# A change to a kernel

A Trainium2 kernel in raw Bass. Each change is traced through the code before it is run; then its result is given, and at the end why.

## The inputs

From the reference program:

~~~python
kernel_name = 'mk_conv_attn_hybrid_d2_conv_nhwc256_r4_418cd7'
~~~

The reference program's inputs, by name, type and shape:

~~~text
x: float32 [32, 56, 56, 64]
L0_conv_kernel: float32 [3, 3, 64, 64]
L1_attn_Wk: float32 [64, 64]
L1_attn_bk: float32 [64]
L1_attn_Wq: float32 [64, 64]
L1_attn_bq: float32 [64]
L1_attn_Wv: float32 [64, 64]
L1_attn_bv: float32 [64]
L1_attn_Wr: float32 [64, 64]
L1_attn_br: float32 [64]
L1_ffn_Wg: float32 [64, 8]
L1_ffn_bg: float32 [8]
L1_ffn_W1: float32 [8, 64, 256]
L1_ffn_b1: float32 [8, 256]
L1_ffn_W2: float32 [8, 256, 64]
L1_ffn_b2: float32 [8, 64]
~~~

## The kernel

This version passes the check below. Parts that the changes do not touch are left out, as marked.

~~~python
from contextlib import ExitStack
import concourse.bass as bass
from concourse import mybir
F32 = mybir.dt.float32
I32 = mybir.dt.int32
U32 = mybir.dt.uint32
ALU = mybir.AluOpType
ACT = mybir.ActivationFunctionType
AX = mybir.AxisListType
IMAGES, HW, C = 32, 56, 64
PAIRS = IMAGES // 2
TOKENS = HW * HW
# ... lines 13 to 15 left out
JB = J // NB
BL = JB * 64
ROWS = HW // NB
TQ, TR = 112, 28
LC = 112
# ... lines 21 to 26 left out
E, HID = 8, 256
# ... lines 28 to 31 left out
CLASSES = E * (E - 1) // 2
BLK = 512
BT = BLK // 128
RW = 132
COL_X, COL_W, COL_ID = C, 2 * C, 2 * C + 2
NOWHERE = 0xFFFFFF
OPENED = -(-2 * TOKENS // BLK)
NO_BLOCK = CLASSES + OPENED * PAIRS
FIRST_TURN = 5
PER_TURN = 12
HALF = BLK // 2
HALVES_MAX = ALL // HALF + CLASSES - 1
TURNS = PAIRS + 2
TAIL0 = PER_TURN * (TURNS - FIRST_TURN)
TAIL = -(-(HALVES_MAX - 2 * TAIL0) // 2)
# ... lines 47 to 50 left out
W2_AT = HID + 1
WW = W2_AT + 2 * (2 * C + 2)
UNIT = 128
assert SLOTS >= 2 * (TAIL0 + TAIL)
TAIL_RING, TAIL_W = 8, 6
assert PER_TURN % RING == 0
EARLY, QUEUED = 6, 2
def guaranteed(pairs):
    return -((CLASSES * (BLK - 1) - pairs * 2 * TOKENS) // BLK)
for turn_ in range(FIRST_TURN, TURNS):
    taken = PER_TURN * (turn_ - FIRST_TURN)
    assert guaranteed(turn_ - 2) >= taken + EARLY + LEAD
    assert guaranteed(turn_ - 1) >= taken + PER_TURN + LEAD
assert guaranteed(PAIRS - 1) >= TAIL0
ENDS, ENDED = PER_TURN - 2, PER_TURN - 1
GUESS = float(0x5f3759df - 0x400000 + 0x40000000)
SPAN = 160.56
BATCHES = tuple((b,) for b in range(NB))
CONV_BATCHES = tuple((b,) for b in range(CB))
GROUPS_OF_ROWS = tuple((i, k) for i in range(2) for k in range(NB))
# ... lines 71 to 220 stand in the diff
    steps = []
    for i in range(PER_TURN):
        for name, at in BLOCK_STEPS:
            if engine in at:
                steps.append((at[engine][i], len(steps), name, (i,), 0))
    for name, args, behind, at in STEPS:
        if engine in at:
            assert len(at[engine]) == len(args), name
# ... lines 229 to 233 left out
PRE_KINDS = ("tx", "gs", "cv", "yt", "k", "qv", "qb", "kt", "cx", "m", "out", "xg", "lg", "rt", "qt")
# ... lines 235 to 244 left out
assert all(max(behind for _, _, behind in PROGRAMS[e]) <= TURNS - PAIRS for e in PROGRAMS)
# ... lines 246 to 255 left out
def build_program(nc, x, conv, Wk, bk, Wq, bq, Wv, bv, Wr, br, Wg, bg, W1, b1, W2, b2, out):
    ctx = ExitStack()
    with ctx:
        def sb(name, shape, dt=F32):
            return ctx.enter_context(nc.sbuf_tensor(name, shape, dt))
        def sem(name):
            return ctx.enter_context(nc.semaphore(name))
        rows = nc.dram_tensor("rows", ((NO_BLOCK + 1) * BLK, RW), F32)
        w_of = nc.dram_tensor("w_of", (CLASSES * 128, WW), F32)
# ... lines 265 to 271 left out
        conv_y = sb("conv_y", [128, TOKENS])
# ... lines 273 to 295 left out
        queue = sb("queue", [2, SLOTS], I32)
# ... lines 297 to 302 left out
        y_sb = sb("y_sb", [128, 2, BLK])
        y_w = sb("y_w", [128, BT, 2, C])
        o_sb = sb("o_sb", [128, 2, BT, C])
        filler = sb("filler", [128, RW])
# ... lines 307 to 310 left out
        t_w1 = t_w[:, :, :, 0:W2_AT]
# ... lines 312 to 314 left out
        Wg2 = sb("Wg2", [128, 2, E])
        ident = sb("ident", [128, 128])
        before = sb("before", [128, 128])
# ... lines 318 to 324 left out
        bq_sb = sb("bq_sb", [LC, 128])
        mix_bv = sb("mix_bv", [128, 128])
        bkr = sb("bkr", [128, 3])
        bg_sb = sb("bg_sb", [128, E])
# ... lines 329 to 337 left out
        w1_raw = keys[:, 0:E * (HID + 1)].rearrange("p (e m) -> p e m", e=E)
        w2_raw = keys[:, 2056:2056 + E * (2 * C + 2)].rearrange("p (e m) -> p e m", e=E)
        w_raw = conv_y[:, 0:512].rearrange("p (w m) -> p w m", w=4)
        conv_raw = conv_y[:, 512:512 + 384].rearrange("p (w m) -> p w m", w=6)
        conv_abs = conv_y[:, 896:896 + 384].rearrange("p (w m) -> p w m", w=6)
        bv_mask = conv_y[:, 1280:1408]
        psum = ctx.enter_context(nc.psum_tensor("psum", [128, 8, 512], F32))
        HB0, PRE0, YB, TB = 0, 2, 6, 7
# ... lines 346 to 352 stand in the diff
                 "qmul_pool ctx_dve "
                 "xn_act loading gate_dve ids_pool gate_act sorting cleared first_cleared scattered0 scattered1 scattered2 scattered3 "
                 "scattered4 scattered5 scattered6 queue_end "
                 "rows_in0 rows_in1 rows_in2 rows_in3 rows_in4 rows_in5 "
# ... lines 357 to 360 left out
                 "t_w0 t_w1 t_w2 t_w3 t_w4 t_w5 t_w6 t_w7 t_x_full t_x_ready t_h_full t_h_ready t_y_half t_y_ready "
                 "t_o_full t_o_read t_o_step t_o_ready t_stored0 t_stored1")
# ... lines 363 to 418 left out
        def blocks_done(name, block, per=1, more=0):
# ... lines 420 to 450 left out
        def tail_done(name, k, per=1):
            return S[name], per * (k + 1)
        def tail_in(name, k, per):
            return S[f"{name}{k % TAIL_RING}"], per * (k // TAIL_RING + 1)
        def tail_stored(k):
            return S[f"t_stored{k % 2}"], 16 * BT * (k // 2 + 1)
        def turn_block(n):
            return (n - FIRST_TURN) * (PER_TURN // RING)
        block = ctx.enter_context(nc.Block())
        @block.sync
        def _(sp):
# ... lines 462 to 481 stand in the diff
                    load_tok(n)
                if name == "raw_free":
                    i, part = a
                    if i == 0 or not isinstance(n, int) or n + 1 < PAIRS:
# ... lines 486 to 491 stand in the diff
                else:
                    dst = rows[bass.ds(k * BLK, blocks * BLK), :]
                return dst.rearrange("(p t) w -> p t w", t=BT)
            def clear(k, cleared):
                sp.dma_start(block_rows(k, 1), block_rows(NO_BLOCK, 1)).then_inc(S[cleared], 16)
            def load_raw(n, i, part):
                src = xp[row(n), i]
                if not isinstance(n, int):
                    src = src.rearrange("o m -> (o m)")
                r = slice(16 * part, min(16 * part + 16, TR))
                body = src.rearrange("(q r c) -> q r c", q=TQ, r=TR)
                loaded = S[f"raw_loaded{i}{part}"]
                sp.dma_start(raw[0:TQ, r, 64:128], body[:, r]).then_inc(loaded, 16)
                sp.dma_start(raw[2:TQ, r, 0:64], body[0:TQ - 2, r]).then_inc(loaded, 16)
            def load_tok(n):
                src = xp[row(n)]
                if not isinstance(n, int):
                    src = src.rearrange("o i m -> (o i) m")
                src = src.rearrange("i (p j c) -> (i p) j c", p=64, c=C)
                sp.dma_start(x_tok[:, :, :], src).then_inc(S["x_loaded"], 16)
            def load_rows(k, count, tokens, w, rows_in, w_in):
                first = sp.value_load(queue[0:1, k:k + 1], min_val=0, max_val=NO_BLOCK * BLK)
                src = rows[bass.ds(first, count), :].rearrange("(p t) w -> p t w", t=count // 128)
                sp.dma_start(tokens, src).then_inc(rows_in, 16)
                of = sp.value_load(queue[1:2, k:k + 1], min_val=0, max_val=(CLASSES - 1) * UNIT)
                sp.dma_start(w, w_of[bass.ds(of, 128), :]).then_inc(w_in, 16)
            def load_block(q4, r):
                load_rows(2 * (q4 * RING + r), BLK, xb[:, r, :, :], wb[:, r, :], S[f"rows_in{r}"], S[f"w_in{r}"])
            def begin():
                sp.wait_ge(S["tables_stored"], 16 * TABLE_STORES)
# ... lines 522 to 525 left out
            def blk(name, q4, i, n, slot):
# ... lines 527 to 538 left out
                if not (isinstance(q4, int) and q4 == 0 and i < RING - LEAD):
                    sp.wait_ge(*ring_done("o_stored", block_at(q4, i + LEAD - RING), 2, 16 * BT))
# ... lines 541 to 552 left out
            def tail(k):
                if TAIL_W <= k + 4 < TAIL:
                    sp.wait_ge(*tail_done("t_y_ready", k + 4 - TAIL_W))
# ... lines 556 to 560 left out
            def end():
                sp.wait_ge(*ring_done("o_stored", LAST, 2, 16 * BT))
                sp.wait_ge(*ring_done("o_stored", block_at(LAST[0], LAST[1] - 1), 2, 16 * BT))
                sp.wait_ge(*tail_stored(TAIL - 2))
                sp.wait_ge(*tail_stored(TAIL - 1))
            turns("sp", sp, pre, blk, begin, last, tail, end)
        @block.gpsimd
        def _(pool):
            count = 0
            def const(ins):
                nonlocal count
                count += 1
                ins.then_inc(S["consts_pool"], 1)
                pool.wait_ge(S["consts_pool"], count)
# ... lines 575 to 606 left out
            def pre(n, name, *a):
                if name == "qn":
# ... lines 609 to 611 left out
                    pool.tensor_tensor(q, q, q_sum[:, b % 2, :].unsqueeze(2).to_broadcast(
                        [LC, CH * 16, GROUPS]), ALU.mult).then_inc(S["qmul_pool"], 1)
# ... lines 614 to 618 left out
                elif name == "sorted":
# ... lines 620 to 622 left out
                    pool.wait_ge(S["first_cleared"], 16 * (CLASSES + 1))
                    pool.wait_ge(*at("cleared", n, 16 * OPENED))
# ... lines 625 to 639 left out
            def tail(k):
                if k >= 3:
                    pool.wait_ge(*tail_done("t_o_ready", k - 3))
# ... lines 643 to 645 left out
            def blk(name, q4, i, n, slot):
                if name == "b_sc" and not (isinstance(q4, int) and q4 == 0 and i == 0):
                    scatter_out(*block_at(q4, i - 1))
# ... lines 649 to 693 stand in the diff
                    act.wait_ge(*at("centred_dve", n, k + 1))
                    act.wait_ge(*at("var_dve", n, k))
                    js = slice(JB * b, JB * b + JB)
                    act.activation(ln_sq[:, :, :], (xc if layer == 0 else xn2)[:, js, :], ACT.Square) \
                        .then_inc(S["ln_act"], 1)
                elif name == "norm":
                    act.wait_ge(*at("gn_dve", n, 19))
                    r = a[0]
                    for i in range(2):
                        scale, shift = gn[:, 14 + i:15 + i], gn[:, 16 + i:17 + i]
                        for h in ((slice(0, 128),) if r > 0 else (slice(64, 128), slice(0, 64))):
                            part = xpad[h, i, 14 * r + int(r == 0 and h.start == 0):14 * r + 14, 1:1 + HW]
                            ins = act.activation(part, part, ACT.Identity, bias=shift[h, :], scale=scale[h, :])
                    ins.then_inc(S["norm_act"], 1)
                elif name == "qv":
# ... lines 709 to 712 left out
                    act.copy(VT[0:LC, c0:c0 + 2, :], part[:, :, 1, :]).then_inc(S["v_act"], 1)
# ... lines 714 to 722 left out
                elif name == "tx":
                    i, grp = a
                    src = bank_of(n, name, *a)
# ... lines 726 to 728 left out
                    dst = xpad[:, i, 0:HW, 1:1 + HW].rearrange("p r (h q) -> p r h q", h=2)[:, :, :, 4 * grp:4 * grp + 4]
                    act.copy(dst, src[:, 0:448].rearrange("p (k r h) -> p r h k", k=4, h=2)) \
                        .then_inc(pre_free(n, fill), 1)
                elif name == "cv":
                    b = a[0]
                    src = bank_of(n, name, b)
# ... lines 735 to 740 left out
                elif name == "qb":
# ... lines 742 to 744 left out
                    src = bank_of(n, name, b)
                    act.copy(Q[:, b % 2, :], src[:, 0:BL]).then_inc(pre_free(n, fill), 1)
# ... lines 747 to 771 left out
            def gelu(q4, i, q):
                for e in range(2):
# ... lines 774 to 777 left out
                    act.activation(h_sb[:, e, q, :], psum[:, HB0 + e, :], ACT.Gelu,
                                   bias=w2b[:, i, e, 2 * C + q:2 * C + q + 1]).then_inc(S["h_ready"], 1)
            def evacuate(q4, i):
                act.wait_ge(*blocks_done("y_full", (q4, i), 1, 1))
                act.wait_ge(*blocks_done("yt_full", block_at(q4, i - 2), 1, 1))
                act.activation(y_sb[:, i % 2, :], psum[:, YB, :], ACT.Identity,
                               bias=w1b[:, i, HID:HID + 1]).then_inc(S["y_free"], 1)
            def turned(q4, i):
# ... lines 786 to 788 left out
                act.copy(xts[C:128, i % 2, :], psum[COL_X:COL_W, TB, :]).then_inc(S["xt_free"], 1)
# ... lines 790 to 796 left out
            def gelu_tail(k, q):
# ... lines 798 to 800 left out
                if k >= 1:
                    act.wait_ge(S["t_y_half"], 2 * (k - 1) + q + 1)
                for v in range(2):
                    t = slice(HALF * v, HALF * v + HALF)
                    for e in range(2):
                        act.activation(h_sb[:, e, q, t], psum[:, HB0 + 2 * q + e, t], ACT.Gelu,
                                       bias=t_w2[:, k % TAIL_W, v, e, 2 * C + q:2 * C + q + 1]) \
                            .then_inc(S["t_h_ready"], 1)
            def tail_x(k):
                act.wait_ge(*tail_done("t_x_full", k))
                if k >= 2:
                    act.wait_ge(S["t_h_full"], 2 * (k - 2) + 2)
                act.copy(xts[0:C, k % 2, :], psum[COL_X:COL_W, T_IN, :])
                act.copy(xts[C:128, k % 2, :], psum[COL_X:COL_W, T_IN, :]).then_inc(S["t_x_ready"], 1)
            def tail(k):
                if k == 0:
                    tail_x(0)
                    tail_x(1)
# ... lines 819 to 833 stand in the diff
        @block.tensor
        def _(pe):
            pe.wait_ge(S["consts_pool"], POOL_CONSTS)
            def prepare_weights():
                pe.wait_ge(S["weights_loaded"], 16 * WEIGHT_LOADS)
                for w in range(4):
                    ins = pe.transpose(psum[:, 0, 128 * w:128 * w + 128], w_raw[:, w, :], ident[:, :])
                ins.then_inc(S["weights_t"], 1)
                pe.wait_ge(S["consts_dve"], DVE_CONSTS - 1)
                pe.matmul(psum[:, 0, 0:128], bv_mask, WT4[:, 3, :], start=True, stop=True).then_inc(S["weights_t"], 1)
                pe.wait_ge(S["consts_dve"], DVE_CONSTS)
# ... lines 845 to 851 stand in the diff
                if name == "tx":
                    i, grp = a
                    if grp in (0, 4):
                        pe.wait_ge(*at(f"raw_loaded{i}{grp // 4}", n, 32))
                    for r in range(4):
                        ins = pe.transpose(dst[:, TQ * r:TQ * r + TQ], raw[0:TQ, 4 * grp + r, :],
                                           ident[0:TQ, 0:TQ])
                elif name == "gs":
                    pe.wait_ge(*at("gn_dve", n, 4))
                    pe.matmul(dst[:, 0:4], pair_mean[:, :], gn[:, 0:4], start=True, stop=True)
                    ins = pe.matmul(dst[:, 4:8], pair_diff[:, :], gn[:, 0:4], start=True, stop=True)
# ... lines 863 to 997 left out
            def hidden_tail(k, q):
                if q == 0:
                    pe.wait_ge(*tail_in("t_w", k, 32))
                    pe.wait_ge(*tail_done("t_x_ready", k))
# ... lines 1002 to 1010 left out
            def outputs_tail(k, q):
                pe.wait_ge(S["t_h_ready"], 8 * k + 4 * q + 4)
                if q == 0 and k >= 2:
                    pe.wait_ge(*tail_done("t_y_ready", k - 2))
# ... lines 1015 to 1020 left out
                ins.then_inc(S["t_y_half"], 1)
            def in_tail(k):
                pe.wait_ge(*tail_in("t_rows", k, 32))
                if k >= 1:
                    pe.wait_ge(*tail_done("t_x_ready", k - 1))
# ... lines 1026 to 1028 left out
            def out_tail(k):
                pe.wait_ge(*tail_done("t_y_ready", k))
                if k >= 1:
                    pe.wait_ge(*tail_done("t_o_read", k - 1))
# ... lines 1033 to 1035 left out
                ins.then_inc(S["t_o_full"], 1)
# ... lines 1037 to 1060 left out
        def _(dve):
            count = 0
            def const(ins, hold=True):
                nonlocal count
                count += 1
                ins.then_inc(S["consts_dve"], 1)
                if hold:
                    dve.wait_ge(S["consts_dve"], count)
# ... lines 1069 to 1077 left out
            dve.wait_ge(S["consts_pool"], POOL_CONSTS)
            const(dve.tensor_scalar(cls[:, 0, :], class_row[:, :], 2.0, None, ALU.mult))
            def prepare_weights():
                dve.wait_ge(S["weights_loaded"], 16 * WEIGHT_LOADS)
# ... lines 1082 to 1087 left out
                dve.wait_ge(S["weights_t"], 1)
                const(dve.tensor_scalar(bv_mask, head_mask[:, :], bkr[:, 2:3], None, ALU.mult))
                const(dve.tensor_copy(WT4[:, :, :], psum[:, 0, :].rearrange("p (w m) -> p w m", w=4)))
                dve.wait_ge(S["weights_t"], 2)
# ... lines 1092 to 1100 left out
            def ln(n, name, layer, b=0):
                k = layer * NB + b
                js = slice(JB * b, JB * b + JB)
                src = x_tok[:, js, :]
                centred = (xc if layer == 0 else xn2)[:, js, :]
                sums, var, rstd, t = (lnv[:, layer, i, :] for i in range(4))
                if name == "ln_m":
                    for free in drained(n, ("yt", b) if layer == 0 else ("out", b)):
                        dve.wait_ge(*free)
                    dve.tensor_reduce(sums[:, js], src, AX.X, ALU.add).then_inc(S["mean_dve"], 1)
# ... lines 1111 to 1130 left out
            def gate(n, name):
# ... lines 1132 to 1225 left out
                elif name in ("queue_a", "last_q"):
                    within, first, other, of = (q_m[:, k, :, :] for k in range(4))
# ... lines 1228 to 1241 left out
                elif name in ("queue_b", "last_b"):
                    fill = ("qt", "end") if last else ("qt",)
                    dve.wait_ge(*filled(n, *fill))
                    src = bank_of(n, *fill)
                    if last or isinstance(n, int) and n == PAIRS - 1:
                        dve.wait_ge(*ring_done("w_in", LAST, RING, 16))
                    elif not isinstance(n, int) or n + 2 >= FIRST_TURN:
                        dve.wait_ge(*ring_done("w_in", block_at(turn_block(n + 2), QUEUED + LEAD - 1), RING, 16))
                    ins = dve.scalar_tensor_tensor(queue[:, :], src[0:2, 0:SLOTS], float(UNIT), queue[:, :],
                                                   ALU.mult, ALU.add)
                    if last:
                        ins.then_inc(S["queue_end"], 1)
                    else:
# ... lines 1255 to 1261 stand in the diff
                    return
                if name in GATE_AT:
                    if not (name == "queue_b" and isinstance(n, int) and n == PAIRS - 1):
                        gate(n, name)
                    return
                fill = (name,) + a
                if name == "stats":
                    i, k = a
                    for free in drained(n, *(("tx", i, grp) for grp in range(NB))):
# ... lines 1271 to 1287 left out
                elif name == "gs_end":
                    dve.wait_ge(*emptied(n, "gs"))
# ... lines 1290 to 1303 left out
                elif name == "yt":
# ... lines 1305 to 1309 left out
                    src = bank_of(n, name, b)[:, 0:BL].rearrange("p (j c) -> p j c", c=C)
                    dve.tensor_tensor(t, src, t, ALU.add).then_inc(pre_free(n, fill), 1)
                elif name == "k":
                    b = a[0]
                    if b == 0 and isinstance(n, int) and n == 0:
                        dve.wait_ge(S["tables_stored"], 16 * TABLE_STORES)
# ... lines 1316 to 1319 left out
                    src = bank_of(n, name, b)
                    dve.tensor_scalar(keys[:, BL * b:BL * b + BL], src[:, 0:BL], bkr[:, 0:1], None,
                                      ALU.add, ALU.max, accum_out=kst[:, b:b + 1]).then_inc(pre_free(n, fill), 1)
                elif name == "qv":
                    b, half = a
                    dve.wait_ge(*filled(n, name, b, half))
                    src = bank_of(n, name, b, half)
# ... lines 1327 to 1358 left out
                elif name == "cx":
                    b = a[0]
                    dve.wait_ge(*filled(n, name, b))
                    src = bank_of(n, name, b)[:, 0:C]
                    if b == 0:
                        dve.tensor_copy(ctx_s[:, :], src).then_inc(pre_free(n, fill), 1)
                    else:
                        dve.wait_ge(*emptied(n, name, b - 1))
                        dve.tensor_tensor(ctx_s[:, :], src, ctx_s[:, :], ALU.add).then_inc(pre_free(n, fill), 1)
# ... lines 1368 to 1373 left out
                elif name == "m":
                    dve.wait_ge(*filled(n, name))
                    src = bank_of(n, name)
# ... lines 1377 to 1379 left out
                elif name == "out":
                    b = a[0]
                    dve.wait_ge(*filled(n, name, b))
                    src = bank_of(n, name, b)[:, 0:BL].rearrange("p (j c) -> p j c", c=C)
# ... lines 1384 to 1386 left out
                elif name == "lg":
                    b = a[0]
                    dve.wait_ge(*filled(n, name, b))
                    src = bank_of(n, name, b)[:, 0:JB * E].rearrange("p (j e) -> p j e", e=E)
                    dve.tensor_tensor(lg[:, JB * b:JB * b + JB, :], src,
                                      bg_sb[:, :].unsqueeze(1).to_broadcast([128, JB, E]), ALU.add) \
                        .then_inc(pre_free(n, fill), 1)
            def combine(q4, i):
                dve.wait_ge(*blocks_done("yt_full", (q4, i), 1, 1))
                y = psum[:, TB, :].rearrange("p (t e c) -> p t e c", t=BT, e=2)
                w = xb[:, i, :, COL_W:COL_W + 2].unsqueeze(3).to_broadcast([128, BT, 2, C])
                if not (isinstance(q4, int) and q4 == 0 and i == 0):
# ... lines 1399 to 1401 left out
                dve.tensor_tensor(y_w[:, :, 0, :], y_w[:, :, 0, :], y_w[:, :, 1, :], ALU.add).then_inc(S["o_step"], 1)
                dve.wait_ge(*blocks_done("o_step", (q4, i), 1, 1))
                if not (isinstance(q4, int) and q4 == 0 and i < 2):
                    dve.wait_ge(*ring_done("o_stored", block_at(q4, i - 2), 2, 16 * BT))
# ... lines 1406 to 1411 stand in the diff
                row = t_xb[:, k % TAIL_RING, :, :]
                y = psum[:, T_OUT, :].rearrange("p (t e c) -> p t e c", t=BT, e=2)
                w = row[:, :, COL_W:COL_W + 2].unsqueeze(3).to_broadcast([128, BT, 2, C])
                dve.wait_ge(*tail_done("t_o_full", k))
                dve.wait_ge(*(tail_done("t_o_ready", k - 1) if k >= 1 else blocks_done("o_ready", LAST, 1, 1)))
                dve.tensor_tensor(y_w[:, :, :, :], y, w, ALU.mult).then_inc(S["t_o_read"], 1)
                dve.wait_ge(*tail_done("t_o_read", k))
                dve.tensor_tensor(y_w[:, :, 0, :], y_w[:, :, 0, :], y_w[:, :, 1, :], ALU.add).then_inc(S["t_o_step"], 1)
                dve.wait_ge(*tail_done("t_o_step", k))
                dve.wait_ge(*(tail_stored(k - 2) if k >= 2 else
                              ring_done("o_stored", block_at(LAST[0], LAST[1] + k - 1), 2, 16 * BT)))
                dve.tensor_tensor(o_sb[:, k % 2, :, :], y_w[:, :, 0, :], row[:, :, 0:C], ALU.add) \
                    .then_inc(S["t_o_ready"], 1)
            def blk(name, q4, i, n, slot):
                if isinstance(n, int) and n == TURNS - 1 and slot in (ENDS, ENDED):
                    for step in ("queue_b", "last_a", "last_q") if slot == ENDS else ("last_b",):
                        gate(PAIRS - 1, step)
                if name == "b_yt" and not (isinstance(q4, int) and q4 == 0 and i == 0):
                    combine(*block_at(q4, i - 1))
            def last():
# ... lines 1432 to 1438 stand in the diff
        'L1_attn_Wr', 'L1_attn_br', 'L1_ffn_Wg', 'L1_ffn_bg', 'L1_ffn_W1', 'L1_ffn_b1', 'L1_ffn_W2', 'L1_ffn_b2']
def kernel(**inputs):
    import numpy as np
    import concourse.bacc as bacc
# ... lines 1443 to 1454 left out
~~~

## The check

Each version is built for the chip and then run in the instruction-level simulator with its race detector on. The run must end, and the outputs must be finite and agree with the reference within bounds. A version can fail by a data race, a semaphore race, a deadlock, NaN or inf, wrong values, a read of memory that it has not written, or a refusal by the build. The simulator fills memory that was never written with NaN and refuses most reads of bytes that still belong to an earlier tile. The race detector takes semaphore waits and drains, with what follows from them, as order. Queue order serves between TensorE's matmuls and transposes, except in the row-tile case below; on another engine it does not order a compute instruction's write after an earlier compute instruction's read, whatever the distance. It also counts as data races, when nothing orders them, two engines on one PSUM bank and 32-partition quadrant, reads included; two matmuls from different row tiles of one tiling mode into one bank and quadrant; and two Pool instructions in which different Q7 cores both read or both write the same 16 partitions, the cores being counted from each operand's start partition. A wait on an engine's compute instruction covers its earlier compute instructions. Most reads of SBUF or PSUM bytes last written under another tensor's name are refused, padding included.

## Change 1, to the kernel above

~~~diff
--- before.py
+++ after.py
@@ -71,150 +71,150 @@
 HALVES = tuple((b, half) for b in range(NB) for half in range(2))
 STEPS = (
     ("clear", tuple((k,) for k in range(OPENED)), 0, dict(
-        sp=(0, 16.41, 16.83, 117.24, 120.68, 121.1, 121.52, 136.69, 137.11, 137.53, 137.95, 138.37, 138.79,))),
+        sp=(0, 0, 17.24, 118.4, 121.84, 122.26, 122.68, 126.97, 127.07, 130.43, 131.23, 131.54, 131.8,))),
     ("tx", GROUPS_OF_ROWS, 0, dict(
-        pe=(1.99, 6.42, 6.86, 9.46, 10.24, 14.45, 14.89, 19.06, 23.93, 25.61, 28.13, 30.48, 32.77, 33.21,),
-        act=(5.11, 7.06, 10.66, 11.16, 12.17, 15.49, 15.99, 27.34, 30.46, 30.95, 32.05, 32.54, 34.22, 35.54,))),
+        pe=(1.99, 6.42, 9.46, 9.62, 10.24, 10.34, 14.89, 23.93, 25.28, 25.61, 28.13, 31.41, 32.09, 33.21,),
+        act=(11.16, 11.28, 11.41, 12.17, 12.42, 13.82, 15.49, 27.34, 30.95, 32.05, 32.54, 34.07, 34.22, 35.54,))),
     ("raw_free", ((0, 0), (0, 1), (1, 0), (1, 1)), 0, dict(
-        sp=(10.1, 15.54, 16.43, 25.63,))),
+        sp=(15.52, 15.8, 15.93, 46.62,))),
     ("stats", tuple((i, k) for i in range(2) for k in range(4)), 0, dict(
         dve=(17.52, 25.99, 29.83, 34.98, 38.52, 42.94, 45.01, 46.91,))),
     ("gs", ((),), 0, dict(
-        pe=(47.95,),
-        act=(7.08,),
-        dve=(49.37,))),
+        pe=(48.03,),
+        act=(3.75,),
+        dve=(49.74,))),
     ("gs_end", ((),), 0, dict(
         dve=(49.82,))),
     ("norm", tuple((r,) for r in range(4)), 0, dict(
-        act=(52.88, 61.23, 77.88, 95.47,))),
+        act=(55.26, 61.23, 78.96, 96.55,))),
     ("cv", CONV_BATCHES, 0, dict(
         pe=(57.29, 62.98, 82.72, 94.73, 103.22, 107.54, 129.95, 137.06,),
-        act=(64.53, 68.79, 87.6, 105.73, 108.1, 114.92, 139.88, 150.85,))),
+        act=(64.53, 68.79, 87.6, 105.73, 108.1, 112.45, 142.5, 150.85,))),
     ("tok", ((),), 0, dict(
-        sp=(153.5,))),
+        sp=(140.16,))),
     ("yt", BATCHES, 0, dict(
-        pe=(151.55, 155.26, 156.93, 167.76, 171.99, 173.83, 178.45,),
-        dve=(164.87, 165.43, 170.04, 173.25, 175.93, 177.55, 180.86,))),
+        pe=(151.55, 155.26, 156.93, 167.76, 171.89, 173.73, 178.35,),
+        dve=(164.35, 165.43, 168.95, 169.94, 175.83, 177.45, 180.76,))),
     ("ln_m", tuple((0, b) for b in range(NB)), 1, dict(
-        dve=(8.41, 8.94, 13.76, 14.3, 16.45, 21.91, 22.45,))),
+        dve=(8.47, 9, 13.66, 14.2, 16.35, 21.81, 22.05,))),
     ("ln_x", tuple((0, b) for b in range(NB)), 1, dict(
-        dve=(10.02, 12.15, 14.84, 19.23, 20.84, 22.99, 23.53,))),
+        dve=(9.92, 12.05, 14.74, 19.13, 20.74, 22.89, 23.43,))),
     ("ln_sq", tuple((0, b) for b in range(NB)), 1, dict(
-        act=(11.65, 14.97, 16.58, 20.43, 22.7, 24.73, 26.82,))),
+        act=(11.55, 14.87, 16.48, 20.33, 22.6, 24.63, 26.72,))),
     ("ln_v", tuple((0, b) for b in range(NB)), 1, dict(
-        dve=(13.22, 15.91, 19.76, 21.38, 24.06, 25.46, 29.29,))),
+        dve=(13.12, 15.81, 19.66, 21.28, 23.96, 25.36, 29.19,))),
     ("ln_r", ((0,),), 1, dict(
-        dve=(30.45,))),
+        dve=(30.35,))),
     ("ln_c", tuple((0, b) for b in range(NB)), 1, dict(
-        dve=(33.36, 33.9, 34.44, 35.46, 41.5, 47.39, 48.83,))),
+        dve=(33.26, 33.8, 34.34, 35.36, 41.4, 47.6, 48.64,))),
     ("k", BATCHES, 1, dict(
-        pe=(34.78, 39.14, 39.64, 43.71, 46.28, 49.23, 49.84,),
-        dve=(37.95, 40.59, 42.03, 46, 48.29, 53.12, 53.65,))),
+        pe=(34.68, 39.04, 39.54, 43.61, 46.18, 49.44, 50.94,),
+        dve=(37.85, 40.49, 41.93, 45.9, 48.5, 53.33, 54.75,))),
     ("qv", HALVES, 1, dict(
-        pe=(34, 35.39, 37.32, 40.43, 41.48, 42.93, 44.33, 45.39, 46.89, 48.46, 50.62, 53.37, 54.63, 55.52,),
-        act=(35.21, 36.88, 39.02, 41.92, 42.81, 44.33, 45.82, 46.71, 48.38, 49.66, 52.11, 56, 56.33, 56.85,),
-        dve=(35.99, 40.22, 41.13, 42.57, 44.64, 45.64, 46.54, 47.93, 49.45, 52.75, 55.56, 58.84, 60.57, 62.31,))),
+        pe=(33.9, 35.29, 37.22, 40.33, 41.38, 42.83, 44.23, 45.29, 46.79, 48.67, 50.83, 52.11, 53.2, 53.58,),
+        act=(35.11, 36.78, 37.85, 38.92, 40.53, 42.71, 44.23, 44.97, 45.72, 46.08, 46.43, 51.09, 56.21, 57.23,),
+        dve=(35.89, 40.12, 41.03, 42.47, 44.54, 45.54, 46.44, 48.14, 49.66, 52.96, 55.77, 59.05, 60.78, 62.52,))),
     ("qs", BATCHES, 1, dict(
-        dve=(54.19, 55.93, 57.47, 59.2, 60.94, 62.68, 64.18,))),
+        dve=(54.4, 56.14, 57.68, 59.41, 61.15, 62.89, 64.39,))),
     ("kmax", ((),), 1, dict(
-        dve=(57.3,))),
+        dve=(57.55,))),
     ("exp", ((0,), (1,)), 1, dict(
-        act=(57.18, 65.68,))),
+        act=(57.92, 65.89,))),
     ("kt", BATCHES, 1, dict(
-        pe=(61.62, 62.44, 66.88, 69.49, 71.27, 73.05, 73.5,),
-        act=(63.44, 63.98, 69.23, 69.81, 71.92, 75.05, 75.63,))),
+        pe=(61.83, 62.65, 67.09, 69.7, 71.48, 73.26, 73.71,),
+        act=(63.65, 64.19, 70.02, 72.13, 72.31, 75.26, 75.84,))),
     ("ksum", ((),), 1, dict(
-        dve=(67.14,))),
+        dve=(66.61,))),
     ("cx", BATCHES, 1, dict(
-        pe=(67.7, 68.59, 70.38, 71.72, 73.95, 76.01, 77.39,),
-        dve=(68.92, 70.38, 71.87, 72.25, 77.45, 77.84, 78.22,))),
+        pe=(67.91, 68.8, 70.59, 71.93, 74.16, 76.22, 77.29,),
+        dve=(69.13, 70.59, 72.08, 72.46, 77.35, 77.74, 78.12,))),
     ("qn", BATCHES, 1, dict(
-        dve=(69.12, 70.61, 74.94, 76.19, 80.03, 81.28, 85.23,),
-        pool=(71.5, 72.58, 76.3, 77.56, 83.9, 84.98, 86.59,))),
+        dve=(69.33, 70.82, 73.7, 77.61, 79.93, 81.24, 85.13,),
+        pool=(68.8, 69.44, 70.57, 71.71, 77.46, 83.8, 86.49,))),
     ("m", ((),), 1, dict(
-        pe=(79.3,),
-        dve=(79.17,))),
+        pe=(79.2,),
+        dve=(79.07,))),
     ("qb", BATCHES, 1, dict(
-        pe=(74.84, 78.29, 79.5, 79.95, 89.72, 90.89, 92.07,),
-        act=(76.2, 79.48, 81.5, 82.28, 90.32, 91.49, 94.08,))),
+        pe=(75.05, 78.19, 79.4, 81.19, 88.99, 90.79, 91.97,),
+        act=(76.41, 79.87, 82.18, 82.44, 91.39, 92.87, 93.98,))),
     ("out", BATCHES, 1, dict(
-        pe=(80.39, 80.9, 88.72, 90.4, 91.57, 92.75, 100.74,),
-        dve=(82.54, 83.08, 90.32, 91.49, 92.67, 97.49, 102.33,))),
+        pe=(80.29, 80.8, 88.62, 90.3, 91.47, 93.43, 101.42,),
+        dve=(82.44, 82.98, 91.39, 91.66, 92.57, 98.17, 103.01,))),
     ("ln_m", tuple((1, b) for b in range(NB)), 1, dict(
-        dve=(83.62, 84.15, 92.03, 93.74, 94.82, 98.56, 105.07,))),
+        dve=(83.52, 84.05, 91.93, 93.64, 94.72, 98.46, 104.97,))),
     ("ln_x", tuple((1, b) for b in range(NB)), 1, dict(
-        dve=(84.69, 86.49, 93.21, 95.36, 99.1, 100.17, 105.74,))),
+        dve=(83.87, 85.67, 93.11, 95.26, 99, 100.07, 105.64,))),
     ("ln_sq", tuple((1, b) for b in range(NB)), 1, dict(
-        act=(82.8, 93.56, 94.95, 98.69, 103.87, 105.21, 106.95,))),
+        act=(82.31, 93.46, 94.85, 98.59, 103.77, 106.85, 107.42,))),
     ("ln_v", tuple((1, b) for b in range(NB)), 1, dict(
-        dve=(90.85, 94.28, 98.02, 99.64, 104.54, 106.28, 107.62,))),
+        dve=(84.86, 94.18, 97.92, 99.54, 104.44, 106.18, 107.52,))),
     ("ln_r", ((1,),), 1, dict(
-        dve=(108.29,))),
+        dve=(109.6,))),
     ("ln_c", tuple((1, b) for b in range(NB)), 1, dict(
-        dve=(111.2, 111.73, 112.27, 115.25, 115.79, 116.81, 119.73,))),
+        dve=(111.21, 111.74, 112.28, 115.26, 115.8, 116.82, 119.74,))),
     ("xg", BATCHES, 1, dict(
-        pe=(113.37, 113.94, 114.66, 119.37, 120.01, 122.23, 126.28,),
-        act=(109.73, 115.37, 116.68, 119.79, 121, 124.44, 126.52,))),
+        pe=(113.27, 113.84, 114.56, 119.27, 119.91, 122.13, 126.18,),
+        act=(109.63, 115.27, 116.58, 119.69, 120.9, 124.34, 126.42,))),
     ("rw", BATCHES, 1, dict(
-        act=(117.38, 121.69, 131.76, 133.9, 138.87, 141.77, 149.83,))),
+        act=(117.28, 121.8, 128.4, 131.66, 138.77, 141.63, 143.56,))),
     ("lg", BATCHES, 1, dict(
-        pe=(115.52, 116.45, 117.98, 122.8, 125.38, 127.53, 128.43,),
-        dve=(116.68, 117.65, 119.6, 124.09, 127.27, 128.66, 129.63,))),
+        pe=(115.42, 116.35, 117.88, 122.7, 125.28, 127.43, 128.33,),
+        dve=(116.58, 117.55, 120.29, 120.84, 127.86, 129.53, 129.59,))),
     ("gate_a", ((),), 1, dict(
-        dve=(129.76,))),
+        dve=(129.66,))),
     ("gate_e", ((),), 1, dict(
-        act=(140.33,))),
+        act=(143.38,))),
     ("route_a", ((),), 1, dict(
-        dve=(136.42,))),
+        dve=(139.32,))),
     ("rt", ((),), 1, dict(
-        pe=(144.6,))),
+        pe=(144.5,))),
     ("gate_b", ((),), 1, dict(
-        dve=(144.07,))),
+        dve=(143.97,))),
     ("route_b", ((),), 1, dict(
-        dve=(146.27,))),
+        dve=(147,))),
     ("route_c", ((),), 1, dict(
-        dve=(150.1,))),
+        dve=(150.68,))),
     ("route_d", ((),), 2, dict(
-        dve=(0,))),
+        dve=(0.41,))),
     ("queue_a", ((),), 2, dict(
-        dve=(5.41,))),
+        dve=(7.17,))),
     ("qt", ((),), 2, dict(
-        pe=(19.6,))),
+        pe=(20.06,))),
     ("queue_b", ((),), 2, dict(
-        dve=(24.6,))),
+        dve=(25.01,))),
     ("ids", ((),), 1, dict(
-        pool=(109.13,))),
+        pool=(109.03,))),
     ("sorted", ((),), 2, dict(
-        pool=(1.89,))),
+        pool=(2.8,))),
     ("sc", tuple((j,) for j in range(J)), 2, dict(
-        pool=(2.91, 3.95, 9.22, 10.26, 11.3, 12.34, 13.38, 14.42, 19.69, 20.73, 21.77, 22.81, 33.65, 42.31, 43.35,
-             44.39, 45.43, 46.47, 47.51, 48.55, 49.59, 50.63, 51.67, 52.71, 53.75, 54.79, 55.83, 56.87, 57.91,
-             58.95, 59.99, 61.03, 62.07, 63.11, 73.65, 78.63, 87.67, 88.71, 89.75, 90.79, 91.83, 92.87, 101.85,
-             102.89, 103.93, 104.97, 106.01, 107.05, 108.09,))),
+        pool=(3.32, 4.36, 9.63, 10.67, 11.71, 12.75, 13.79, 14.83, 20.1, 21.14, 22.18, 23.22, 34.06, 42.72,
+            43.76, 44.8, 45.84, 46.88, 47.92, 48.96, 50, 51.04, 52.08, 53.12, 54.16, 55.2, 56.24, 57.28, 58.32,
+            59.36, 60.42, 61.46, 62.5, 63.54, 73.57, 78.55, 87.62, 88.66, 89.7, 90.74, 91.78, 92.82, 101.8,
+            102.82, 103.83, 104.87, 105.91, 106.95, 107.99,))),
 )
 BLOCK_STEPS = (
     ("b_h0", dict(
-        pe=(0.02, 8.15, 15.23, 24.26, 31.42, 56.41, 81.68, 102.45, 123.86, 135.96, 146.13, 153.22),
-        act=(1.42, 9.28, 18.54, 25.26, 33.03, 72.58, 92.38, 108.54, 127.91, 137.19, 147.37, 154.46))),
+        pe=(0.02, 6.81, 16.49, 25.9, 32.31, 56.41, 81.68, 102.45, 123.86, 135.96, 146.13, 153.22,),
+        act=(1.42, 9.28, 19.8, 26.9, 33.92, 72.58, 92.38, 108.54, 124.08, 137.19, 149.38, 154.46,))),
     ("b_ev", dict(
-        act=(0, 8.68, 19.73, 23.23, 31.44, 62.83, 88.04, 106.18, 123.83, 134.92, 145.91, 153.6))),
+        act=(0, 8.68, 20.99, 24.87, 32.33, 62.83, 88.04, 106.18, 123.83, 134.92, 145.91, 153.6,))),
     ("b_h1", dict(
-        pe=(2.86, 10.99, 20.45, 27.08, 36.88, 75.57, 94.29, 117.53, 129.51, 142.53, 150.09, 156.48),
-        act=(2.6, 12.67, 20.96, 27.84, 43.14, 76.7, 97.08, 118.4, 129.09, 142.79, 151.29, 156.13))),
+        pe=(2.86, 10.99, 21.71, 28.72, 37.77, 75.57, 94.29, 117.53, 129.51, 142.53, 150.09, 156.48,),
+        act=(2.6, 12.67, 22.22, 29.48, 44.03, 76.7, 93.82, 118.4, 129.09, 144.22, 151.29, 156.13,))),
     ("b_xt", dict(
-        pe=(0, 3.5, 12.73, 28.46, 38.59, 69.93, 78.73, 101.73, 121.29, 126.92, 143.27, 149.29),
-        act=(0.3, 7.55, 13.85, 29.33, 39.35, 70.8, 79.98, 99.21, 122.71, 132.78, 144.79, 152.48))),
+        pe=(0, 3.5, 13.99, 30.1, 39.48, 69.93, 78.73, 101.73, 121.29, 126.92, 143.27, 149.29,),
+        act=(0.3, 7.55, 15.11, 30.97, 40.24, 70.8, 79.98, 99.21, 122.71, 132.78, 144.79, 152.48,))),
     ("b_y0", dict(
-        pe=(4.24, 15.98, 20.9, 28.91, 51.68, 87.04, 99.06, 111.64, 134.28, 143.92, 150.53, 158.22))),
+        pe=(4.24, 15.98, 22.16, 30.55, 52.57, 87.04, 99.06, 111.64, 134.28, 143.92, 150.53, 158.22,))),
     ("b_yt", dict(
-        pe=(1.56, 9.79, 25.95, 33.55, 42.38, 72.61, 93.24, 112.43, 124.45, 141.38, 147.23, 154.32),
-        dve=(2.71, 10.56, 27.7, 36.36, 65.55, 73.13, 95.89, 112.81, 124.22, 142.48, 148.51, 156.49))),
+        pe=(1.56, 9.79, 26.93, 32.77, 43.27, 72.61, 93.24, 112.43, 124.45, 141.38, 147.23, 154.32,),
+        dve=(2.71, 12.95, 28.96, 38, 66.44, 73.13, 95.89, 112.81, 124.22, 142.48, 148.51, 156.49,))),
     ("b_ld", dict(
-        sp=(0.02, 10.97, 25.61, 28.66, 35.7, 44.36, 47.38, 114.22, 117.66, 121.94, 133.67, 150.48))),
+        sp=(0.02, 5.06, 16.07, 18.26, 26.5, 45.55, 48.57, 114.22, 117.66, 121.94, 133.67, 156.57,))),
     ("b_y1", dict(
-        pe=(5.37, 17.44, 22.88, 30.03, 52.92, 88.28, 100.29, 120.85, 135.51, 145.69, 152.78, 159.18))),
+        pe=(5.37, 17.44, 24.14, 31.67, 53.81, 88.28, 100.29, 120.85, 135.51, 145.69, 152.78, 159.18,))),
     ("b_sc", dict(
-        pool=(4.99, 15.46, 29.42, 38.08, 67.27, 79.67, 97.62, 115.38, 127.4, 144.2, 150.23, 158.22))),
+        pool=(4.99, 15.46, 30.68, 44.83, 68.16, 79.67, 97.51, 115.38, 122.58, 129.79, 154.86, 159.11,))),
 )
 BLOCK_KINDS = tuple(name for name, _ in BLOCK_STEPS)
 def program(engine):
@@ -346,7 +346,7 @@
         T_Y, T_OUT, T_IN = (4, 6), 5, 7
         def sems(names):
             return {name: sem(name) for name in names.split()}
-        S = sems("weights_loaded consts_pool consts_dve weights_t tables_stored "
+        S = sems("weights_loaded experts_loaded consts_pool consts_dve weights_t tables_stored "
                  "x_loaded raw_loaded00 raw_loaded01 raw_loaded10 raw_loaded11 "
                  "pre_full0 pre_full1 pre_full2 pre_full3 pre_free0 pre_free1 pre_free2 pre_free3 "
                  "gn_dve norm_act mean_dve centred_dve var_dve rsqrt_dve normed_dve ln_act v_act qs_dve kmax_dve exp_act "
@@ -462,20 +462,17 @@
             def row(n):
                 return n if isinstance(n, int) else bass.ds(n, 1)
             def pre(n, name, *a):
-                if name == "clear":
-                    if isinstance(n, int) and n == 0 and a[0] == 0:
-                        sp.wait_ge(S["consts_dve"], 1)
-                        load_raw(0, 0, 0)
-                        load_raw(0, 0, 1)
-                        sp.wait_ge(S["consts_pool"], POOL_CONSTS)
-                        load_tok(0)
-                        sp.dma_start(block_rows(NO_BLOCK, 1), filler[:, :].unsqueeze(1).to_broadcast([128, BT, RW])) \
-                            .then_inc(S["first_cleared"], 16)
-                        sp.wait_ge(S["first_cleared"], 16)
-                    if isinstance(n, int) and n == 0:
+                if name == "clear" and n > 0:
+                    if n == 1:
                         for c in range(a[0], CLASSES, OPENED):
                             clear(c, "first_cleared")
                     clear(n * OPENED + CLASSES + a[0], "cleared")
+                elif name == "clear" and a[0] == 0:
+                    sp.wait_ge(S["consts_dve"], 1)
+                    load_raw(0, 0, 0)
+                    load_raw(0, 0, 1)
+                    sp.wait_ge(S["consts_dve"], 3)
+                    load_weights(0)
                 if name == "tok" and not (isinstance(n, int) and n == 0):
                     sp.wait_ge(*at("xn_act", n, 0))
                     sp.sem_inc(S["loading"], 1)
@@ -486,6 +483,58 @@
                         sp.wait_ge(*filled(n, "tx", i, 3 if part == 0 else 6))
                         sp.sem_inc(S["loading"], 1)
                         load_raw(n + i, 1 - i, part)
+                    if n == 0 and a == (0, 1):
+                        load_weights(1)
+                        load_tok(0)
+                        load_experts()
+                    if n == 0 and a == (1, 1):
+                        fill_first()
+                        store_tables()
+                        clear_first()
+            def weight(dst, src):
+                sp.dma_start(dst, src, allow_slow_non_contiguous=True).then_inc(S["weights_loaded"], 16)
+            def expert(dst, src):
+                sp.dma_start(dst, src, allow_slow_non_contiguous=True).then_inc(S["experts_loaded"], 16)
+            def load_weights(i):
+                h = slice(64 * i, 64 * i + 64)
+                for w, mat in enumerate((Wq, Wv, Wk, Wr)):
+                    weight(w_raw[h, w, h], mat)
+                weight(conv_raw[h, 0:3, :], conv[i].rearrange("x ci co -> ci x co"))
+                weight(Wg2[h, i, :], Wg)
+                weight(bkr[h, 0:1], bk.rearrange("(c o) -> c o", o=1))
+                weight(bkr[h, 1:2], br.rearrange("(c o) -> c o", o=1))
+                weight(bq_sb[:, h], bq.unsqueeze(0).to_broadcast([LC, 64]))
+                weight(bkr[h, 2:3], bv.rearrange("(c o) -> c o", o=1))
+                if i == 1:
+                    weight(conv_raw[64:128, 3:6, :], conv[2].rearrange("x ci co -> ci x co"))
+                    weight(bg_sb[:, :], bg.unsqueeze(0).to_broadcast([128, E]))
+            def load_experts():
+                expert(w1_raw[0:C, :, 0:HID], W1.rearrange("e d h -> d e h"))
+                expert(w1_raw[0:C, :, HID:HID + 1], b2.rearrange("e (c o) -> c e o", o=1))
+                for q in range(2):
+                    expert(w2_raw[:, :, C * q:C * q + C], W2[:, 128 * q:128 * q + 128, :].rearrange("e p c -> p e c"))
+                    expert(w2_raw[:, :, 2 * C + q:2 * C + q + 1],
+                         b1[:, 128 * q:128 * q + 128].rearrange("e (p o) -> p e o", o=1))
+            def store_tables():
+                sp.wait_ge(S["experts_loaded"], 16 * EXPERT_LOADS)
+                for k in range(1, E):
+                    first = k * (k - 1) // 2
+                    w1_of = w_of[:, 0:W2_AT].rearrange("(c h d) m -> h d c m", c=CLASSES, h=2)[:, :, first:first + k, :]
+                    w2_of = w_of[:, W2_AT:WW].rearrange("(c p) (h m) -> h p c m", c=CLASSES, h=2)[:, :, first:first + k, :]
+                    sp.dma_start(w1_of[0], w1_raw[0:C, 0:k, :]).then_inc(S["tables_stored"], 16)
+                    sp.dma_start(w1_of[1], w1_raw[0:C, k:k + 1, :].to_broadcast([C, k, HID + 1])) \
+                        .then_inc(S["tables_stored"], 16)
+                    sp.dma_start(w2_of[0], w2_raw[:, 0:k, :]).then_inc(S["tables_stored"], 16)
+                    sp.dma_start(w2_of[1], w2_raw[:, k:k + 1, :].to_broadcast([128, k, 2 * C + 2])) \
+                        .then_inc(S["tables_stored"], 16)
+            def fill_first():
+                sp.wait_ge(S["consts_pool"], POOL_CONSTS)
+                sp.dma_start(block_rows(NO_BLOCK, 1), filler[:, :].unsqueeze(1).to_broadcast([128, BT, RW])) \
+                    .then_inc(S["first_cleared"], 16)
+            def clear_first():
+                sp.wait_ge(S["first_cleared"], 16)
+                for c in range(OPENED):
+                    clear(CLASSES + c, "cleared")
             def block_rows(k, blocks):
                 if isinstance(k, int):
                     dst = rows[k * BLK:(k + blocks) * BLK, :]
@@ -649,45 +698,8 @@
             turns("pool", pool, pre, blk, None, lambda: scatter_out(*LAST), tail, lambda: None)
         @block.scalar
         def _(act):
-            loads = 0
-            def load(dst, src):
-                nonlocal loads
-                act.dma_start(dst, src, allow_slow_non_contiguous=True).then_inc(S["weights_loaded"], 16)
-                loads += 1
-            act.wait_ge(S["consts_dve"], 3)
-            for i in range(2):
-                h = slice(64 * i, 64 * i + 64)
-                for w, mat in enumerate((Wq, Wv, Wk, Wr)):
-                    load(w_raw[h, w, h], mat)
-                load(conv_raw[h, 0:3, :], conv[i].rearrange("x ci co -> ci x co"))
-                load(Wg2[h, i, :], Wg)
-                load(bkr[h, 0:1], bk.rearrange("(c o) -> c o", o=1))
-                load(bkr[h, 1:2], br.rearrange("(c o) -> c o", o=1))
-                load(bq_sb[:, h], bq.unsqueeze(0).to_broadcast([LC, 64]))
-                load(bkr[h, 2:3], bv.rearrange("(c o) -> c o", o=1))
-            load(conv_raw[64:128, 3:6, :], conv[2].rearrange("x ci co -> ci x co"))
-            load(bg_sb[:, :], bg.unsqueeze(0).to_broadcast([128, E]))
-            load(w1_raw[0:C, :, 0:HID], W1.rearrange("e d h -> d e h"))
-            load(w1_raw[0:C, :, HID:HID + 1], b2.rearrange("e (c o) -> c e o", o=1))
-            for q in range(2):
-                load(w2_raw[:, :, C * q:C * q + C], W2[:, 128 * q:128 * q + 128, :].rearrange("e p c -> p e c"))
-                load(w2_raw[:, :, 2 * C + q:2 * C + q + 1],
-                     b1[:, 128 * q:128 * q + 128].rearrange("e (p o) -> p e o", o=1))
-            assert loads == WEIGHT_LOADS
             def pre(n, name, *a):
                 fill = (name,) + a
-                if name == "gs" and isinstance(n, int) and n == 0:
-                    act.wait_ge(S["weights_loaded"], 16 * WEIGHT_LOADS)
-                    for k in range(1, E):
-                        first = k * (k - 1) // 2
-                        w1_of = w_of[:, 0:W2_AT].rearrange("(c h d) m -> h d c m", c=CLASSES, h=2)[:, :, first:first + k, :]
-                        w2_of = w_of[:, W2_AT:WW].rearrange("(c p) (h m) -> h p c m", c=CLASSES, h=2)[:, :, first:first + k, :]
-                        act.dma_start(w1_of[0], w1_raw[0:C, 0:k, :]).then_inc(S["tables_stored"], 16)
-                        act.dma_start(w1_of[1], w1_raw[0:C, k:k + 1, :].to_broadcast([C, k, HID + 1])) \
-                            .then_inc(S["tables_stored"], 16)
-                        act.dma_start(w2_of[0], w2_raw[:, 0:k, :]).then_inc(S["tables_stored"], 16)
-                        act.dma_start(w2_of[1], w2_raw[:, k:k + 1, :].to_broadcast([128, k, 2 * C + 2])) \
-                            .then_inc(S["tables_stored"], 16)
                 if name == "ln_sq":
                     layer, b = a
                     k = NB * layer + b
@@ -819,15 +831,6 @@
                 if k < TAIL:
                     gelu_tail(k, 0)
                     gelu_tail(k, 1)
-                if 1 <= k <= TAIL:
-                    act.wait_ge(S["t_y_half"], 2 * k)
-                    if k >= 3:
-                        act.wait_ge(*tail_done("t_o_full", k - 3))
-                    for v in range(2):
-                        t = slice(HALF * v, HALF * v + HALF)
-                        ins = act.activation(y_sb[:, (k - 1) % 2, t], psum[:, T_Y[(k - 1) % 2], t], ACT.Identity,
-                                             bias=t_w1[:, (k - 1) % TAIL_W, v, HID:HID + 1])
-                    ins.then_inc(S["t_y_ready"], 1)
                 if k + 2 < TAIL:
                     tail_x(k + 2)
             turns("act", act, pre, blk, lambda: turned(0, 0), lambda: evacuate(*LAST), tail, lambda: None)
@@ -845,7 +848,7 @@
             def pre(n, name, *a):
                 if name not in PRE_KINDS:
                     return
-                if name == "gs" and isinstance(n, int) and n == 0:
+                if name == "tx" and a == (1, 0) and n == 0:
                     prepare_weights()
                 dst, full = bank_of(n, name, *a), S[f"pre_full{place(n, (name,) + a)[0]}"]
                 pe.wait_ge(*empty(n, name, *a))
@@ -1255,7 +1258,7 @@
                         ins.then_inc(pre_free(n, fill), 1)
                 assert steps - GATE_AT[name] == GATE_LEN[name], name
             def pre(n, name, *a):
-                if name == "gs" and isinstance(n, int) and n == 0:
+                if name == "stats" and a == (1, 0) and n == 0:
                     prepare_weights()
                 if name in ("ln_m", "ln_x", "ln_v", "ln_r", "ln_c"):
                     ln(n, name, *a)
@@ -1406,6 +1409,15 @@
                 dve.tensor_tensor(o_sb[:, i % 2, :, :], y_w[:, :, 0, :], xb[:, i, :, 0:C], ALU.add) \
                     .then_inc(S["o_ready"], 1)
             def tail(k):
+                if 1 <= k <= TAIL:
+                    dve.wait_ge(S["t_y_half"], 2 * k)
+                    if k >= 3:
+                        dve.wait_ge(*tail_done("t_o_full", k - 3))
+                    for v in range(2):
+                        t = slice(HALF * v, HALF * v + HALF)
+                        ins = dve.tensor_scalar(y_sb[:, (k - 1) % 2, t], psum[:, T_Y[(k - 1) % 2], t],
+                                                t_w1[:, (k - 1) % TAIL_W, v, HID:HID + 1], None, ALU.add)
+                    ins.then_inc(S["t_y_ready"], 1)
                 k -= 2
                 if not 0 <= k < TAIL:
                     return
@@ -1432,7 +1444,7 @@
                 combine(*LAST)
             turns("dve", dve, pre, blk, None, last, tail, lambda: None)
 TABLE_STORES = 4 * (E - 1)
-WEIGHT_LOADS = 2 * 10 + 2 + 2 + 4
+WEIGHT_LOADS, EXPERT_LOADS = 2 * 10 + 2, 2 + 4
 POOL_CONSTS = 2 + 3 + 10 + 2 + 4 + 2 + 2
 DVE_CONSTS = 3 + E + 2 + 2 + 1 + 6 + 3
 _INS = ['x', 'L0_conv_kernel', 'L1_attn_Wk', 'L1_attn_bk', 'L1_attn_Wq', 'L1_attn_bq', 'L1_attn_Wv', 'L1_attn_bv',
~~~

### Trace

1. Hunks in order.
 - STEPS and BLOCK_STEPS: only time stamps move, which reorders each queue. `clear` now has two entries at 0; sp `tok` goes from 153.5 to 140.16 and the last `b_ld` from 150.48 to 156.57.
 - Semaphores: `experts_loaded` is added.
 - sp: turn 0 loads weights, experts and tokens, fills the spare block, stores the `w_of` tables and clears rows.
 - act prologue: the weight loads and, at `gs`, the table stores are removed.
 - act tail: the y_sb evacuation is removed.
 - pe: `prepare_weights` moves from `gs` to `tx` (1,0).
 - dve: `prepare_weights` moves from `gs` to `stats` (1,0).
 - dve tail: gains the evacuation as `tensor_scalar`.
 - Constants: WEIGHT_LOADS = 22, EXPERT_LOADS = 6.

2. Counts. `load_weights(i)` issues 4 matrices, conv, Wg2, bk, br, bq and bv: 10. For i=1 two more follow, giving 22. `load_experts` issues 2 plus 2*2 = 6. `store_tables` issues 4 for each k of 1..7: 28 = TABLE_STORES. Waits of 352, 96 and 448 can all be reached, each only with the full set landed.

3. Clears. OPENED = ceil(6272/512) = 13 and CLASSES = 28. `first_cleared` gets 1 from `fill_first` and, in turn 1, the union of range(a0, 28, 13) for a0 = 0..12, which is 28. Total 29*16, matching pool's `16 * (CLASSES + 1)`. Pair 0's `cleared` gets 13 from `clear_first` at indices 28..40; pair 1 writes 41..53. `sorted` has behind = 2, so turn 1's clears come before turn 2's scatter. The clears read NO_BLOCK, and `sp.wait_ge(S["first_cleared"], 16)` stands before the first of them, with only the fill having incremented by then. This closes.

4. Does `n > 0` break if n is a register? `row` allows a non-integer n, and the new tests `n > 0`, `n == 1` and `n == 0` drop the isinstance guard. The body of `turns` is left out, so whether n is ever symbolic in `clear`, `raw_free`, `tx` or `stats` cannot be settled; for an integer n the branches are right.

5. Turn 0 on sp and pe: a cycle? Order on sp: `clear` 0 loads image 0's raw data and weights(0); `raw_free` (0,0) at 15.52 waits for tx (0,3); (0,1) at 15.8 waits for tx (0,6), then issues raw part 1, weights(1), tokens and experts; (1,0) waits for tx (1,3). PE's `tx` times put (0,6) at 14.89 and (1,0) at 23.93. So PE passes all of image 0 before `prepare_weights` waits for 352, and weights(1) depends on tx (0,6) alone. No cycle there.

6. DVE in turn 0. `stats` (0,0..3) at 17.52 to 34.98 need tx of image 0 drained by act, whose times run 11.16 to 15.49. Then (1,0) at 38.52 runs `prepare_weights`, which waits for the weights and then `weights_t` 1, set by PE before its wait for `consts_dve`. PE resumes when DVE's constants are done and reaches tx (1,0). DVE needs no tx of image 1 before preparing. This closes.

7. PSUM of the moved preparation: the transposes and the mask matmul use bank 0. PRE0 = 2 places prework banks at 2..5, and bank 0 belongs to hidden blocks that begin at turn 5. Act may still be draining tx in banks 2..5, a different bank, so no collision arises.

8. Does `load_tok(0)` lose its wait for POOL_CONSTS? That wait was dropped. But `raw_free` (0,1) waits for tx (0,6) on PE, and PE starts with `pe.wait_ge(S["consts_pool"], POOL_CONSTS)`. The order follows transitively. `fill_first` keeps its own wait before reading filler.

9. Act no longer waits for `weights_loaded`. `cv` on act overwrites conv_y, home of w_raw, conv_raw and bv_mask. It drains PE's cv, which follows PE's wait for `DVE_CONSTS`, which follows DVE's weight reads and all 22 loads. `keys` holds the experts: DVE's first `k` of pair 0 waits for `tables_stored` 448, and those stores follow `experts_loaded` 96. sp's `begin` waits for the tables before reading w_of. The raw operands are ordered against reuse.

10. Zero fills: sp waits for `consts_dve` 3 before `load_weights(0)`, the same threshold act had. weights(1) follows on the same sequencer, so it inherits it; so do the experts.

11. Tail evacuation, operands. DVE reads bank T_Y (4 or 6), takes an SBUF [128,1] scalar and writes fp32 SBUF; one PSUM tensor input, and the Trainium skill says pointer scalars do not count against that limit. Halves v=0,1 write disjoint columns; the increment on the second covers the first.

12. Tail at k=1: waits `t_y_half` 2 (both halves of item 0), writes y_sb slot 0. Could act's `evacuate` or PE's b_yt still use y_sb? DVE ran `combine(*LAST)` in `last`, waiting for `yt_full` of LAST, which follows act's evacuation and PE's reads of both slots. At k=3: slot 0 again, waiting for `t_o_full` of item 0, so out_tail(0) has read it. At k=TAIL: item TAIL-1, guarded by out_tail(TAIL-3). t_w1 has landed because PE's hidden_tail waits on it and `t_y_half` follows.

13. Deadlock in the tail? DVE tail(k) evacuates k-1, then combines k-2. The combine needs out_tail(k-2), which needs `t_y_ready` of k-2, given in tail(k-1), and `t_o_read` of k-3, also given in tail(k-1) by its combine. Evacuating k-1 needs outputs(k-1), which need t_y_ready of k-3 and gelu(k-1). Gelu needs outputs(k-2). Every edge points backwards.

14. Waits removed with act's block. gelu_tail keeps its own `t_y_half` wait, 2*(k-1)+q+1, so h_sb is not overwritten under outputs(k-1). tail_x(k+2) keeps `t_h_full` 2k+2. sp reuses t_w after `t_y_ready`, which follows outputs, hence gelu's bias reads and hidden's reads. The bank-side waits of hidden_tail are left out; the printed act waits do not depend on the removed ones.

15. Reordered queues, samples. In the turns with blocks, PE tx index 4 (10.24) needs a bank freed by act tx 1 (11.28). Act's earlier b_h0[1] at 9.28 and b_xt[1] at 7.55 need PE steps at 6.81 and 3.5, both ahead of 10.24. sp `tok` at 140.16 blocks until act's last `rw` at 143.56; sp's next step, the last `b_ld`, feeds blocks LEAD ahead. No cycle in these samples; ring checks are left out.

16. Forecast: the riskiest access is DVE's y_sb write after act's and PE's last use, closed by `combine(*LAST)` waiting for `yt_full`; the early preparation is closed by raw_free (0,1) depending only on image 0. What remains is the hidden turn driver and the reordering. A pass is expected.

Verdict before the run: it passes the check (chance of passing: 77 in 100).

### Result

The version passed the check. It also gave the right result on a Trainium2 chip.

## Why change 1 passed

A near version failed with a data race:

~~~text
RaceCondition: Single-core race (core 0)
WRITE(conv_y) without proper synchronization with prior op WRITE(conv_y) that updates weights_loaded to 176, but this WRITE only waited on weights_loaded >= 0. Both are SDMA packets (numbered per (queue, engine) ring, over the whole run, in the order their producers registered them): prior is packets on HWDGE queue of SP (qSPDynamicHW) engines 0,1,2,3,4,5,6,7,8,9,10,11,12,13,14,15 (#14 on engine 0); current is packets on HWDGE queue of SP (qSPDynamicHW) engines 0,1,2,3,4,5,6,7,8,9,10,11,12,13,14,15 (#29 on engine 0): same ring (engine 0), but no packet from #14 up to (not including) #29 carrie [cut]
[cut]
~~~

From that version to this one:

~~~diff
--- before.py
+++ after.py
@@ -506,6 +506,6 @@
                 weight(bq_sb[:, h], bq.unsqueeze(0).to_broadcast([LC, 64]))
                 weight(bkr[h, 2:3], bv.rearrange("(c o) -> c o", o=1))
-                weight(conv_raw[64:128, 3:6, :], conv[2].rearrange("x ci co -> ci x co"))
                 if i == 1:
+                    weight(conv_raw[64:128, 3:6, :], conv[2].rearrange("x ci co -> ci x co"))
                     weight(bg_sb[:, :], bg.unsqueeze(0).to_broadcast([128, E]))
             def load_experts():
~~~

The printed lines hold if the DMAs counted by `weights_loaded` write disjoint bytes, because `weight()` has no wait between its DMAs. The likeliest break was the `conv[2]` load. With i=0 or 1, `h` separates the destinations of the ten loads that both calls issue, while `conv_raw[64:128, 3:6, :]` names fixed partitions. Under `if i == 1:` it is issued once.

In the near version it stood outside that test. The i=0 call issued it as its eleventh load, and 11 * 16 = 176 is the message's prior value; the i=1 call wrote the same part of `conv_y` again. The current write had only waited on `weights_loaded >= 0`, so nothing ordered the two. The pair is named by buffer and count; that it is this line is confirmed by the one line that differs. The Trainium skill's page on DMA states the rule: two DMAs on one engine and queue are not ordered, and the completion semaphore is the ordering a kernel has.

By the code the near version also issued 11 + 12 = 23 loads against `WEIGHT_LOADS` of 22, so a wait for 352 could pass with one load still landing. No run shows that effect. In this version 10 + 12 = 22.

The trace in hindsight. The forecast was right. Step 2 came nearest: it counted 10 loads, then 12, and so fixed `conv[2]` as issued once, but it did not ask whether two loads share a destination. Step 16 named the `y_sb` write instead as the riskiest access.

Steps 4, 9, 12 and 15 lean on lines left out: the body of `turns`, act's `cv` copy, the order of `last` and `tail`, and what raises `xn_act`. The pass settles, for the simulator, the doubts about symbolic n and the reordered queues; the chip run adds one right result.

To carry over. When DMA loads are moved into a helper called once per half, check that a load with a fixed destination is issued in one call alone, and that the number issued equals the constant the waits use.
